# A change to a kernel

A Trainium2 kernel in raw Bass. Each change is traced through the code before it is run; then its result is given, and at the end why.

## The inputs

From the reference program:

~~~python
kernel_name = 'mk_perceiver_d1_seqx_r4_ab7ae9'
~~~

The reference program's inputs, by name, type and shape:

~~~text
x: float32 [1, 128, 256]
ctx_1024: float32 [1, 12544, 256]
L0_xattn_W: float32 [256, 256]
L0_xattn_b: float32 [256]
L0_attn_proj_w: float32 [256, 768]
L0_attn_proj_b: float32 [768]
L0_attn_filter_time: float32 [2, 1, 512, 256]
L0_ffn_norm_g: float32 [256]
L0_ffn_norm_b: float32 [256]
L0_ffn_slot_g: float32 [256]
L0_ffn_slot_b: float32 [256]
L0_ffn_scale: float32 [1]
L0_ffn_slot_embeds: float32 [16, 64, 256]
L0_ffn_Wg: float32 [16, 256, 512]
L0_ffn_bg: float32 [16, 512]
L0_ffn_Wu: float32 [16, 256, 512]
L0_ffn_bu: float32 [16, 512]
L0_ffn_Wd: float32 [16, 512, 256]
L0_ffn_bd: float32 [16, 256]
~~~

## The kernel

This version passes the check below. Parts that the changes do not touch are left out, as marked.

~~~python
import concourse.bass as bass
from concourse import mybir
from contextlib import ExitStack
def perceiver_kernel(nc, x, ctx_in, xattn_W, proj_w, proj_b, filter_time, norm_g, norm_b,
                     scale, slot_embeds, Wg, Wu, Wd, biases, columns, tables, out):
    fp32 = mybir.dt.float32
    fp32r = mybir.dt.float32r
    ALU = mybir.AluOpType
    ACT = mybir.ActivationFunctionType
    AX = mybir.AxisListType
    P = 128
    D = x.shape[2]
    DK = D // P
# ... lines 14 to 16 left out
    GROUPS = -(-TILES // GT)
    LAST = GROUPS - 1
    LAST_T = TILES - LAST * GT
    RING = 4
    LOOPS = (GROUPS - 5) // RING
    FIRST = 3
    ORDER = filter_time.shape[0]
    E, SL = slot_embeds.shape[0], slot_embeds.shape[1]
    F = Wg.shape[2]
    FC = F // P
    PAIRS = E * SL // P
    SLOTS = E * SL
    WSLOTS = 6
    EARLY = 2
    BSLOTS = 3
    PIECES = ((0, 1), (1, 4), (4, 8))
# ... lines 33 to 38 left out
    with st:
        def sem(name):
            return st.enter_context(nc.semaphore(name))
        def sb(name, shape, dt=fp32, where=st):
            return where.enter_context(nc.sbuf_tensor(name, shape, dt))
        bank = [st.enter_context(nc.psum_tensor(f"bank{i}", [P, 512], fp32)) for i in range(8)]
        tab = sb("tab", [P, 5, P])
        ident, dft_c, dft_s, inv_c, inv_s = (tab[:, i, :] for i in range(5))
        x_sb = sb("x_sb", [P, D])
        x1 = sb("x1", [P, D])
        x2 = sb("x2", [P, D])
        xh = sb("xh", [P, D])
        xhT = sb("xhT", [P, DK, P])
        xn = sb("xn", [P, D])
        xnT = sb("xnT", [P, DK, P])
        stat6 = sb("stat6", [P, 6])
        mv = sb("mv", [P, 2])
        rstd = sb("rstd", [P, 1])
        neg_half = sb("neg_half", [P, PAIRS])
        zero = sb("zero", [P, 1])
        col = sb("col", [P, 5, DK])
        scale_b = sb("scale_b", [P, 1])
        g_row = sb("g_row", [P, 2, D])
# ... lines 62 to 64 left out
        linv = sb("linv", [P, 1])
        O = sb("O", [P, D + 2])
        slots_or_se = sb("slots_or_se", [P, DK * SLOTS])
        se = slots_or_se[:, :].rearrange("p (j d) -> p j d", d=D)
        slotsT = slots_or_se[:, :].rearrange("p (k s) -> p k s", k=DK)
        se_stat = sb("se_stat", [P, PAIRS, 6])
        se_mv = sb("se_mv", [P, PAIRS, 2])
        se_rstd = sb("se_rstd", [P, PAIRS])
        y_sum, l_eps = negm[:, 0:1], alpha[:, 0:1]
        spare = se_stat[:, :, :].rearrange("p j s -> p (j s)")
        se_shift, stat12 = spare[:, 0:PAIRS], spare[:, PAIRS:PAIRS + 12]
        mid = ExitStack()
        pw = sb("pw", [P, DK, 3 * D], fp32, mid)
        pb = sb("pb", [P, 3 * D], fp32, mid)
        filt = sb("filt", [P, ORDER, D], fp32, mid)
        spec = sb("spec", [P, ORDER, 3, D], fp32, mid)
        seT = sb("seT", [P, DK, SLOTS], fp32, mid)
# ... lines 82 to 87 left out
        bias = sb("bias", [P, BSLOTS, 2 * F + D])
# ... lines 89 to 96 left out
        WW = sb("WW", [P, DK, D + 1], fp32, pre)
# ... lines 98 to 107 left out
        ffn = ExitStack()
        late_gu = [sb(f"late_gu{i}", [P, 2, 2, DK, F], fp32, ffn) for i in range(EARLY, WSLOTS - 1)] + [last_gu]
        late_d = [sb(f"late_d{i}", [P, 2, FC, D], fp32, ffn) for i in range(EARLY, WSLOTS - 1)] + [last_d]
        dT = sb("dT", [P, PAIRS, P], fp32, ffn)
        combT = dT
        disp = sb("disp", [P, P], fp32, ffn)
        disp_hi = sb("disp_hi", [P, 4 * P], fp32r, ffn)
        disp_lo = sb("disp_lo", [P, 4 * P], fp32r, ffn)
        xn_hi = sb("xn_hi", [P, D], fp32r, ffn)
        xn_lo = sb("xn_lo", [P, D], fp32r, ffn)
        comb = sb("comb", [P, SLOTS], fp32, ffn)
        cmax = sb("cmax", [P, PAIRS], fp32, ffn)
        csum = sb("csum", [P, PAIRS], fp32, ffn)
# ... lines 121 to 133 stand in the diff
        hidT = sb("hidT", [P, FC, P], fp32, ffn)
        ffn.close()
        ld_ident = sem("ld_ident")
        ld_x, ld_W, ld_tab, ld_scale = sem("ld_x"), sem("ld_W"), sem("ld_tab"), sem("ld_scale")
        ld_se, ld_col, ld_row, ld_filt = sem("ld_se"), sem("ld_col"), sem("ld_row"), sem("ld_filt")
# ... lines 139 to 147 left out
        var_rdy, rstd_rdy = sem("var_rdy"), sem("rstd_rdy")
# ... lines 149 to 152 left out
        q_ps, qhi_rdy, q_rdy = sem("q_ps"), sem("qhi_rdy"), sem("q_rdy")
        s0_ps, s0_rdy = sem("s0_ps"), sem("s0_rdy")
# ... lines 155 to 160 stand in the diff
        score_ps, negm_rdy = sem("score_ps"), sem("negm_rdy")
        prob_rdy, alpha_rdy = sem("prob_rdy"), sem("alpha_rdy")
        pT_ps, pThi_rdy, pTlo_rdy = sem("pT_ps"), sem("pThi_rdy"), sem("pTlo_rdy")
        chi_rdy, chi2_rdy, clo_rdy = sem("chi_rdy"), sem("chi2_rdy"), sem("clo_rdy")
        pv_ps, O_upd, one_set, l_rdy = (sem("pv_ps"), sem("O_upd"), sem("one_set"),
# ... lines 166 to 177 stand in the diff
        gate_ps, up_ps, gate_rdy, up_rdy = sem("gate_ps"), sem("up_ps"), sem("gate_rdy"), sem("up_rdy")
        gelu_rdy, hid_rdy, hidT_ps, hidT_rdy = (sem("gelu_rdy"), sem("hid_rdy"), sem("hidT_ps"),
# ... lines 180 to 225 left out
        def cols(h):
            return slice(h * P, (h + 1) * P)
        block = st.enter_context(nc.Block())
        @block.sync
        def _(sp):
            sp.dma_start(x_sb[:, :], x[0, :, :]).then_inc(ld_x, 16)
            sp.dma_start(W_sb[:, :, 0:D], xattn_W.rearrange("(k p) d -> p k d", p=P)).then_inc(ld_W, 16)
# ... lines 233 to 236 left out
            sp.wait_ge(ld_W, 16)
            load_rows(1)
            load_rows(2)
            load_rows(3)
            sp.dma_start(se, slot_embeds.rearrange("(j a) s d -> (a s) j d", a=2)).then_inc(ld_se, 16)
# ... lines 242 to 247 stand in the diff
                    sp.wait_ge(clo_rdy, n * RING + (u + 1))
                    sp.dma_start(raw[:, u, :, :], ctx_v[:, bass.ds(n * (RING * GT) + (RING + u) * GT, GT), :]
                                 ).then_inc(ld_raw[u], 16)
                    if u < 2:
                        sp.dma_start(early_gu[:, u, bass.ds(n, 1), :, :].rearrange("p e k f -> p (e k) f"),
# ... lines 253 to 258 left out
            for g in range(RING * (FEED + 1), GROUPS):
                sp.wait_ge(score_ps, g - RING + 1)
                sp.wait_ge(clo_rdy, g - RING + 1)
                load_rows(g)
                if g == RING * (FEED + 1):
                    sp.dma_start(pw[:, :, :], proj_w.rearrange("(k p) e -> p k e", p=P)).then_inc(ld_pw, 16)
                    sp.dma_start(pb[:, :], proj_b.rearrange("(a n) -> a n", a=1).broadcast_to([P, 3 * D])
                                 ).then_inc(ld_pw, 16)
                if g == RING * (FEED + 1) + 1:
                    for i, v in enumerate((norm_g, norm_b)):
                        sp.dma_start(g_row[:, i, :], v.rearrange("(a n) -> a n", a=1).broadcast_to([P, D])
                                     ).then_inc(ld_row, 16)
# ... lines 271 to 276 left out
            sp.wait_ge(pv_ps, GROUPS)
            load_down(sp, EARLY)
            load_down(sp, EARLY + 1)
            for p in range(EARLY + 2, WSLOTS):
                if p == WSLOTS - 1:
                    sp.wait_ge(z_rdy, 1)
                load_hidden(sp, p)
                if p == WSLOTS - 1:
                    sp.wait_ge(L_ps, len(PIECES))
                load_down(sp, p)
            def reload_hidden(p):
                sp.wait_ge(up_ps, p - WSLOTS + 1)
                load_hidden(sp, p)
            def reload_down(p):
                sp.wait_ge(down_ps, p - WSLOTS + 1)
# ... lines 292 to 295 left out
            for h in range(2):
                sp.wait_ge(res_rdy, h + 1)
# ... lines 298 to 316 stand in the diff
            def square_W(d):
                for e in range(DK):
# ... lines 319 to 327 left out
            def spectrum(o):
                pe.wait_ge(ld_filt, 16)
                pe.wait_ge(ld_tab, 16)
                nc.tensor.matmul(bank[4 + o][:, 0:D], dft_s, filt[:, o, :], start=True, stop=True)
                nc.tensor.matmul(bank[4 + o][:, D:2 * D], dft_c, filt[:, o, :], start=True, stop=True
                                 ).then_inc(spec_ps, 1)
# ... lines 334 to 411 left out
            with pe.Fori(0, LOOPS) as n:
                for u in range(RING):
                    step(n, FIRST + u)
            for i in range(FIRST + RING * LOOPS, GROUPS + 2):
                step(None, i)
# ... lines 417 to 424 stand in the diff
                for h in range(2):
                    last = nc.tensor.matmul(bank[V_BANK[h]][:, 0:P], xhT[:, k, :], pw[:, k, cols(h)],
                                            start=(k == 0), stop=(k == DK - 1))
                    if k == DK - 1:
                        last.then_inc(proj_ps, 1)
            def project(lo, hi, b):
                for k in range(DK):
# ... lines 432 to 448 stand in the diff
                    for i, dft in enumerate((dft_c, dft_s)):
                        last = nc.tensor.matmul(bank[FREQ_BANK[h]][:, cols(i)], dft, vbuf[:, o, cols(h)],
# ... lines 451 to 510 stand in the diff
                last.then_inc(disp_ps, 1)
            def gather(n):
                lo, hi = PIECES[n]
                pe.wait_ge(disp_rdy, n + 1)
                pe.wait_ge(xn_rdy, 1)
                for k in range(DK):
                    b, at = SLOTS_AT[n][k]
# ... lines 518 to 526 left out
            def combine_transpose(half):
                pe.wait_ge(cexp_rdy, half + 1)
                if half == 1:
                    pe.wait_ge(combT_rdy, 1)
                for j in range(4):
# ... lines 532 to 544 stand in the diff
                if p < EARLY:
# ... lines 546 to 553 left out
                last.then_inc(done, 1)
# ... lines 555 to 611 left out
            for p in range(PAIRS + 1):
                if p < PAIRS:
                    if p in (0, 1, 3):
                        pe.wait_ge(slots_rdy, {0: 2, 1: 4, 3: 6}[p])
                    if p >= 2:
# ... lines 617 to 624 stand in the diff
                if p == PAIRS:
# ... lines 626 to 652 left out
        def _(act):
# ... lines 654 to 676 left out
            for k in range(DK):
                act.wait_ge(q_ps, k + 1)
                nc.scalar.activation(q_hi[:, k, :], bank[Q_BANK[k]][:, 0:P], ACT.Identity,
                                     bias=WW[:, k, D:D + 1]).then_inc(qhi_rdy, 1)
            def spectrum(o):
                act.wait_ge(spec_ps, o + 1)
                nc.scalar.activation(spec[:, o, 0:2, :].rearrange("p a d -> p (a d)"), bank[4 + o][:, :], ACT.Copy
                                     ).then_inc(spec_rdy, 1)
                nc.scalar.activation(spec[:, o, 2, :], bank[4 + o][:, 0:D], ACT.Copy, scale=-1.0
                                     ).then_inc(spec_rdy, 1)
# ... lines 687 to 699 left out
            def exps(loop, g, n):
# ... lines 701 to 703 left out
                nc.scalar.activation(prob[:, g % 2, 0:n], nsc[:, g % 2, 0:n], ACT.Exp, scale=-1.0,
                                     bias=negm[:, g % RING:g % RING + 1]).then_inc(prob_rdy, 1)
                nc.scalar.activation(alpha[:, g % RING:g % RING + 1],
                                     negm[:, (g - 1) % RING:(g - 1) % RING + 1], ACT.Exp, scale=-1.0,
                                     bias=negm[:, g % RING:g % RING + 1]).then_inc(alpha_rdy, 1)
# ... lines 709 to 725 left out
            for i in range(2, FIRST):
                step(None, i)
            with act.Fori(0, LOOPS) as n:
                for u in range(RING):
# ... lines 730 to 770 stand in the diff
                last.then_inc(dexp_rdy, 1)
            def copy_slots(n):
                lo, hi = PIECES[n]
                b, at = SLOTS_AT[n][1]
# ... lines 775 to 799 stand in the diff
                    act.wait_ge(rmax_rdy, 1)
                    act.wait_ge(LT_ps, 3)
                    for half in range(2):
                        nc.scalar.activation(comb[:, half * 512:(half + 1) * 512],
                                             comb[:, half * 512:(half + 1) * 512], ACT.Exp, bias=rmax[:, 0:1],
                                             accum_out=rs[:, half:half + 1]).then_inc(cexp_rdy, 1)
# ... lines 806 to 813 left out
                if p == PAIRS - 1:
                    nc.scalar.activation(hidT[:, 0:2, :].rearrange("p c s -> p (c s)"),
                                         bank[LAST_T_BANK[0]][:, 0:2 * P], ACT.Copy).then_inc(hidT_rdy, 1)
# ... lines 817 to 819 left out
                if p >= 1 and p - 1 + BSLOTS < PAIRS:
                    act.wait_ge(eout_rdy, p)
                    load_bias(act, p - 1 + BSLOTS)
        @block.gpsimd
# ... lines 824 to 830 stand in the diff
                nc.gpsimd.tensor_tensor(dst, src, neg_half[:, 0:width], ALU.pow).then_inc(rstd_rdy, 1)
            power(0, rstd[:, 0:1], mv[:, 1:2], 1)
# ... lines 833 to 846 left out
            with pool.Fori(0, LOOPS) as n:
# ... lines 848 to 855 stand in the diff
            count = [0]
            def link(ins):
                count[0] += 1
                ins.then_inc(dve_n, 1)
                dve.wait_ge(dve_n, count[0])
# ... lines 861 to 863 left out
            def norm(n, src, dst, done):
                mean_and_variance(src)
                nc.vector.tensor_scalar(mv[:, 1:2], mv[:, 1:2], EPS, None, ALU.add).then_inc(var_rdy, 1)
                if n == 0:
                    dve.wait_ge(ld_col, 16)
                    nc.vector.tensor_copy(W_sb[:, :, D], col[:, 0, :]).then_inc(bcol_set, 1)
                dve.wait_ge(rstd_rdy, n + 1)
                nc.vector.tensor_scalar(dst, src, mv[:, 0:1], rstd[:, 0:1], ALU.subtract, ALU.mult
                                        ).then_inc(done, 1)
            nc.vector.memset(O[:, :], 0.0).then_inc(idle_set, 1)
            nc.vector.memset(minus[:, :], -1.0).then_inc(minus_set, 1)
            nc.vector.memset(negm[:, RING - 1:RING], BIG)
# ... lines 876 to 902 stand in the diff
                    nc.vector.tensor_tensor(cT_lo[:, g % 2, h, 0:n], bank[h][:, 0:n],
                                            cT_hi[:, g % 2, h, 0:n].bitcast(fp32), ALU.subtract
                                            ).then_inc(cTlo_rdy, 1)
            def running_max(loop, g, n):
# ... lines 907 to 912 left out
                nc.vector.tensor_scalar(nsc[:, g % 2, 0:n], bank[2 + g % 2][:, 0:n], s0[:, 0:1],
                                        negm[:, (g - 1) % RING:(g - 1) % RING + 1], ALU.add, ALU.min,
                                        accum_out=negm[:, r:r + 1]).then_inc(negm_rdy, 1)
            def prob_lo(loop, g, n):
                dve.wait_ge(pThi_rdy, times(loop, g + 1))
                nc.vector.tensor_tensor(pT_lo[:, g % 2, 0:n], bank[4 + g % 2][:, 0:n],
                                        pT_hi[:, g % 2, 0:n].bitcast(fp32), ALU.subtract).then_inc(pTlo_rdy, 1)
# ... lines 920 to 942 left out
            for k in range(DK):
                dve.wait_ge(qhi_rdy, k + 1)
                nc.vector.scalar_tensor_tensor(out=q_lo[:, k, :], in0=bank[Q_BANK[k]][:, 0:P],
                                               scalar=WW[:, k, D:D + 1], in1=q_hi[:, k, :].bitcast(fp32),
                                               op0=ALU.add, op1=ALU.subtract).then_inc(q_rdy, 1)
# ... lines 948 to 950 left out
            dve.wait_ge(s0_rdy, 1)
# ... lines 952 to 971 stand in the diff
            y, total = xn, O[:, D:D + 1]
            link(nc.vector.scalar_tensor_tensor(out=y[:, :], in0=x_sb[:, :], scalar=total, in1=O[:, 0:D],
                                                op0=ALU.mult, op1=ALU.add, accum_out=y_sum))
            for h in range(2):
                nc.vector.tensor_scalar(xh[:, cols(h)], y[:, cols(h)], float(D), y_sum, ALU.mult, ALU.subtract
                                        ).then_inc(xh_rdy, 1)
            link(nc.vector.tensor_scalar(l_eps, total, total, EPS * D * D, ALU.mult, ALU.mult))
# ... lines 979 to 995 stand in the diff
                    for i in range(2):
                        nc.vector.tensor_tensor(prod[:, h, i, :, :],
# ... lines 998 to 1006 stand in the diff
                        nc.vector.tensor_tensor(vbuf[:, o + 1, cols(h)], bank[CONV_BANK[h]][:, 0:P],
# ... lines 1008 to 1016 stand in the diff
                        link(nc.vector.bn_stats(stat12[:, 6 * h:6 * h + 6], x2[:, cols(h)]))
# ... lines 1018 to 1033 stand in the diff
                return nc.vector.tensor_reduce(cmax[:, lo:hi],
                                               bank[LT_BANK[n]][:, 0:(hi - lo) * P].rearrange("p (j n) -> p j n", n=P),
# ... lines 1036 to 1042 stand in the diff
                w = (hi - lo) * P
                dve.wait_ge(disphi_rdy, n)
                nc.vector.tensor_tensor(disp_lo[:, 0:w], bank[DISP_BANK[n]][:, 0:w],
                                        disp_hi[:, 0:w].bitcast(fp32), ALU.subtract).then_inc(disp_rdy, 1)
            def copy_slots(n):
                lo, hi = PIECES[n]
                b, at = SLOTS_AT[n][0]
# ... lines 1050 to 1060 stand in the diff
                                    ).then_inc(xnlo_rdy, 1)
            for p in range(PAIRS + 1):
                if p < PAIRS:
                    dve.wait_ge(ld_bias[p % BSLOTS], 32 * (p // BSLOTS + 1))
# ... lines 1065 to 1076 stand in the diff
                        nc.vector.tensor_reduce(rmax[:, :], comb[:, :], AX.X, ALU.max, negate=True
                                                ).then_inc(rmax_rdy, 1)
# ... lines 1079 to 1081 left out
                    nc.vector.scalar_tensor_tensor(out=up[:, :], in0=bank[UP_BANK[p % 2]][:, :],
                                                   scalar=cinv[:, p:p + 1], in1=bias[:, p % BSLOTS, F:2 * F],
                                                   op0=ALU.mult, op1=ALU.add).then_inc(up_rdy, 1)
# ... lines 1085 to 1090 left out
                    nc.vector.tensor_tensor(hid[:, :], gate[:, p % 2, :], up[:, :], ALU.mult).then_inc(hid_rdy, 1)
                    if p == 0:
                        copy_slots(1)
                        dispatch_max(2).then_inc(cmax_rdy, 1)
# ... lines 1095 to 1128 left out
def kernel(**inputs):
# ... lines 1130 to 1135 left out
    def add(name, a):
        arrays[name] = a
        args.append(nc.dram_tensor(name, a.shape, _mybir.dt.from_np(a.dtype), kind="ExternalInput").ap())
# ... lines 1139 to 1149 left out
~~~

## The check

Each version is built for the chip and then run in the instruction-level simulator with its race detector on. The run must end, and the outputs must be finite and agree with the reference within bounds. A version can fail by a data race, a semaphore race, a deadlock, NaN or inf, wrong values, a read of memory that it has not written, or a refusal by the build. The simulator fills memory that was never written with NaN and refuses most reads of bytes that still belong to an earlier tile.

## Change 1, to the kernel above

~~~diff
--- before.py
+++ after.py
@@ -121,13 +121,17 @@
         cinv = sb("cinv", [P, PAIRS], fp32, ffn)
         rmax = sb("rmax", [P, 1], fp32, ffn)
         rs = sb("rs", [P, 4], fp32, ffn)
-        ones_sq = sb("ones_sq", [P, P], fp32, ffn)
-        diag = sb("diag", [P, P], fp32, ffn)
+        bdot = sb("bdot", [P, PAIRS], fp32, ffn)
+        beta = sb("beta", [P, PAIRS], fp32, ffn)
+        b_neg = sb("b_neg", [P, 1], fp32, ffn)
+        b_col = sb("b_col", [P, DK], fp32, ffn)
         conv = ExitStack()
         p_sb = sb("p_sb", [P, 3 * D], fp32, conv)
         vbuf = sb("vbuf", [P, 2, D], fp32, conv)
         prod = sb("prod", [P, 2, 2, 2, P], fp32, conv)
         conv.close()
+        b_row, junk = p_sb[:, 0:D], p_sb[:, D:2 * D]
+        rows_dram = nc.dram_tensor("rows_dram", (SLOTS + D,), fp32, kind="Internal").ap()
         gate = sb("gate", [P, 2, F], fp32, ffn)
         up = sb("up", [P, F], fp32, ffn)
         hid = sb("hid", [P, F], fp32, ffn)
@@ -155,6 +159,12 @@
         stat_rdy = sem("stat_rdy")
         se_rdy, seT_ps, seT_rdy = sem("se_rdy"), sem("seT_ps"), sem("seT_rdy")
         gs_rdy = sem("gs_rdy")
+        bcol_rdy, st_brow, ld_brow = sem("bcol_rdy"), sem("st_brow"), sem("ld_brow")
+        bdot_rdy, beta_rdy, st_beta, ld_beta = sem("bdot_rdy"), sem("beta_rdy"), sem("st_beta"), sem("ld_beta")
+        sum_rdy, p2s_rdy, p2_rdy = sem("sum_rdy"), sem("p2s_rdy"), sem("p2_rdy")
+        linv_rdy, x1_rdy = sem("linv_rdy"), sem("x1_rdy")
+        xc_rdy = [sem(f"xc_rdy{k}") for k in range(DK)]
+        xcT_rdy = [sem(f"xcT_rdy{k}") for k in range(DK)]
         shift_rdy, hidT2_rdy = sem("shift_rdy"), sem("hidT2_rdy")
         spec_ps, spec_rdy = sem("spec_ps"), sem("spec_rdy")
         cT_ps, cThi_rdy, cTlo_rdy = sem("cT_ps"), sem("cThi_rdy"), sem("cTlo_rdy")
@@ -166,12 +176,11 @@
                                          sem("l_rdy"))
         proj_ps, v_rdy, freq_ps = sem("proj_ps"), sem("v_rdy"), sem("freq_ps")
         prod_rdy, conv_ps = sem("prod_rdy"), sem("conv_ps")
-        z_rdy, zT_ps, xn_rdy, xnT_rdy = sem("z_rdy"), sem("zT_ps"), sem("xn_rdy"), sem("xnT_rdy")
-        L_ps, L_rdy, LT_ps, LT_rdy = sem("L_ps"), sem("L_rdy"), sem("LT_ps"), sem("LT_rdy")
+        z_rdy, xcT_ps, xn_rdy = sem("z_rdy"), sem("xcT_ps"), sem("xn_rdy")
+        L_ps, L_rdy, LT_ps = sem("L_ps"), sem("L_rdy"), sem("LT_ps")
         cmax_rdy, dexp_rdy = sem("cmax_rdy"), sem("dexp_rdy")
         disp_ps, disp_rdy, disphi_rdy = sem("disp_ps"), sem("disp_rdy"), sem("disphi_rdy")
         xnhi_rdy, xnlo_rdy = sem("xnhi_rdy"), sem("xnlo_rdy")
-        sq_set, diag_rdy, shift_ps, dsum_ps = sem("sq_set"), sem("diag_rdy"), sem("shift_ps"), sem("dsum_ps")
         slots_ps, slots_rdy = sem("slots_ps"), sem("slots_rdy")
         rmax_rdy, cexp_rdy = sem("rmax_rdy"), sem("cexp_rdy")
         combT_ps, combT_rdy = sem("combT_ps"), sem("combT_rdy")
@@ -242,6 +251,12 @@
             sp.dma_start(filt[:, :, :], filter_time[:, 0, 0:P, :].rearrange("o t d -> t o d")
                          ).then_inc(ld_filt, 16)
             sp.dma_start(tab[:, 1:5, :], tables[:, 1:5, :]).then_inc(ld_tab, 16)
+            sp.wait_ge(bcol_rdy, 1)
+            sp.dma_start(rows_dram[SLOTS:SLOTS + D].rearrange("(k p) -> p k", p=P), b_col[:, :],
+                         allow_slow_non_contiguous=True).then_inc(st_brow, 16)
+            sp.wait_ge(st_brow, 16)
+            sp.dma_start(b_row, rows_dram[SLOTS:SLOTS + D].rearrange("(a n) -> a n", a=1).broadcast_to([P, D])
+                         ).then_inc(ld_brow, 16)
             with sp.Fori(0, FEED) as n:
                 for u in range(RING):
                     sp.wait_ge(score_ps, n * RING + (u + 1))
@@ -298,19 +313,21 @@
                 sp.dma_start(out[0, :, cols(h)], x1[:, cols(h)]).then_inc(st_out, 16)
             sp.wait_ge(st_out, 32)
         LT_BANK = (6, 7, 1)
-        L_BANK = (1, 4, 0)
-        DISP_BANK = (None, 3, 0)
+        L_BANK = (3, 4, 0)
+        DISP_BANK = (2, 3, 0)
         SLOTS_AT = (((1, 0), (5, 0)), ((4, 0), (5, 0)), ((7, 0), (0, 0)))
         UP_BANK = (2, 0)
-        SE_BANK = (6, 4, 2, 6)
+        SE_BANK = (7, 2, 0, 2)
+        SE_PIECE = ((0, 0), (1, 0), (0, 1), (1, 1))
+        XC_BANK = (7, 1)
         V_BANK, FREQ_BANK, CONV_BANK = (2, 0), (4, 1), (5, 3)
         MIX_BANK = (1, 5)
         LAST_T_BANK, LAST_DOWN_BANK = (3, 0), (4, 6)
         @block.tensor
         def _(pe):
-            def keep_busy(n):
+            def keep_busy(n, b=0):
                 for _ in range(n):
-                    nc.tensor.transpose(bank[0][:, 0:P], ident, ident)
+                    nc.tensor.transpose(bank[b][:, 0:P], ident, ident)
             pe.wait_ge(idle_set, 1)
             for _ in range(3):
                 nc.tensor.matmul(bank[7][:, 0:D], O[:, 0:P], O[:, 0:D], start=True, stop=True)
@@ -417,8 +434,17 @@
             pe.wait_ge(pTlo_rdy, GROUPS)
             for o in range(ORDER):
                 spectrum(o)
-            keep_busy(1)
             transpose_xh(pe, 1)
+            def transpose_slots(n):
+                k, half = SE_PIECE[n]
+                pe.wait_ge(se_rdy, 4 * (half + 1))
+                if n == 3:
+                    pe.wait_ge(seT_rdy, 2)
+                for j in range(4):
+                    last = nc.tensor.transpose(bank[SE_BANK[n]][:, j * P:(j + 1) * P],
+                                               se[:, 4 * half + j, k * P:(k + 1) * P], ident)
+                last.then_inc(seT_ps, 1)
+            transpose_slots(0)
             pe.wait_ge(ld_pw, 32)
             for k in range(DK):
                 pe.wait_ge(xhT_rdy, k + 2)
@@ -432,17 +458,8 @@
                     last = nc.tensor.matmul(bank[b][:, 0:hi - lo], xhT[:, k, :], pw[:, k, lo:hi],
                                             start=(k == 0), stop=(k == DK - 1))
                 last.then_inc(proj_ps, 1)
-            def transpose_slots(n):
-                k, half = n // 2, n % 2
-                pe.wait_ge(se_rdy, 4 * (half + 1))
-                if n == 3:
-                    pe.wait_ge(seT_rdy, 1)
-                for j in range(4):
-                    last = nc.tensor.transpose(bank[SE_BANK[n]][:, j * P:(j + 1) * P],
-                                               se[:, 4 * half + j, k * P:(k + 1) * P], ident)
-                last.then_inc(seT_ps, 1)
             project(D, 2 * D, 6)
-            pe.wait_ge(spec_rdy, 2 * ORDER)
+            pe.wait_ge(spec_rdy, 2)
             for o in range(ORDER):
                 for h in range(2):
                     pe.wait_ge(v_rdy, 2 * o + h + 1)
@@ -451,60 +468,43 @@
                                                 start=True, stop=True)
                     last.then_inc(freq_ps, 1)
                 if o == 0:
+                    pe.wait_ge(seT_rdy, 1)
                     project(2 * D, 3 * D, 7)
+                    pe.wait_ge(spec_rdy, 2 * ORDER)
+                else:
+                    transpose_slots(1)
+                    transpose_slots(2)
                 for h in range(2):
+                    pe.wait_ge(sum_rdy, 2 * o + h + 1)
                     for i, inv in enumerate((inv_s, inv_c)):
-                        pe.wait_ge(prod_rdy, 4 * o + 2 * h + i + 1)
-                        for j in range(2):
-                            last = nc.tensor.matmul(bank[CONV_BANK[h]][:, 0:P], inv, prod[:, h, i, j, :],
-                                                    start=(i == 0 and j == 0), stop=(i == 1 and j == 1))
+                        last = nc.tensor.matmul(bank[CONV_BANK[h]][:, 0:P], inv, prod[:, h, i, 0, :],
+                                                start=(i == 0), stop=(i == 1))
                     last.then_inc(conv_ps, 1)
-            for n in range(4):
-                transpose_slots(n)
-            keep_busy(6)
-            pe.wait_ge(z_rdy, 1)
+            transpose_slots(3)
+            keep_busy(4, 4)
             for k in range(DK):
-                last = nc.tensor.transpose(bank[(7, 1)[k]][:, k * P:(k + 1) * P], xh[:, k * P:(k + 1) * P], ident)
-            last.then_inc(zT_ps, 1)
-            keep_busy(4)
-            pe.wait_ge(xnT_rdy, DK)
-            pe.wait_ge(seT_rdy, 4)
-            def logits(n, chunks=range(DK)):
+                pe.wait_ge(xc_rdy[k], 1)
+                nc.tensor.transpose(bank[XC_BANK[k]][:, 0:P], x_sb[:, cols(k)], ident).then_inc(xcT_ps, 1)
+            keep_busy(2, 4)
+            def logits(n, chunks=range(DK), part=None):
                 lo, hi = PIECES[n]
+                lo, hi = (lo * P, hi * P) if part is None else (lo * P + part * 2 * P, lo * P + (part + 1) * 2 * P)
+                at = lo - PIECES[n][0] * P
                 for k in chunks:
-                    last = nc.tensor.matmul(bank[L_BANK[n]][:, 0:(hi - lo) * P], xnT[:, k, :],
-                                            seT[:, k, lo * P:hi * P], start=(k == 0), stop=(k == DK - 1))
-                if k == DK - 1:
+                    last = nc.tensor.matmul(bank[L_BANK[n]][:, at:at + hi - lo], xnT[:, k, :],
+                                            seT[:, k, lo:hi], start=(k == 0), stop=(k == DK - 1))
+                if k == DK - 1 and part != 0:
                     last.then_inc(L_ps, 1)
-            def transposed_logits():
-                for k in range(DK):
-                    last = nc.tensor.matmul(bank[LT_BANK[0]][:, 0:P], seT[:, k, 0:P], xnT[:, k, :],
-                                            start=(k == 0), stop=(k == DK - 1))
-                last.then_inc(LT_ps, 1)
-            def first_logits():
-                for k in range(DK):
-                    nc.tensor.matmul(bank[3][:, 0:P], xnT[:, k, :], seT[:, k, 0:P], start=(k == 0), stop=False)
-            def shift_logits():
-                pe.wait_ge(sq_set, 1)
-                pe.wait_ge(diag_rdy, 1)
-                nc.tensor.matmul(bank[3][:, 0:P], ones_sq[:, :], diag[:, :], start=False, stop=True
-                                 ).then_inc(shift_ps, 1)
-            def dispatch_sums():
-                nc.tensor.matmul(bank[2][:, 0:1], disp[:, 0:P], ones_sq[:, 0:1], start=True, stop=True
-                                 ).then_inc(dsum_ps, 1)
-            def first_logits_back():
-                pe.wait_ge(LT_rdy, 1)
-                nc.tensor.transpose(bank[L_BANK[0]][:, 0:P], dT[:, 0, :], ident).then_inc(L_ps, 1)
             def transpose_logits(n):
                 lo, hi = PIECES[n]
-                pe.wait_ge(L_rdy, n if n == 1 else len(PIECES))
+                pe.wait_ge(L_rdy, n + 1)
                 for c in range(lo, hi):
                     last = nc.tensor.transpose(bank[LT_BANK[n]][:, (c - lo) * P:(c - lo + 1) * P],
                                                comb[:, c * P:(c + 1) * P], ident)
                 last.then_inc(LT_ps, 1)
             def transpose_dispatch(n):
                 lo, hi = PIECES[n]
-                pe.wait_ge(dexp_rdy, n)
+                pe.wait_ge(dexp_rdy, n + 1)
                 for c in range(lo, hi):
                     last = nc.tensor.transpose(bank[DISP_BANK[n]][:, (c - lo) * P:(c - lo + 1) * P],
                                                dT[:, c, :], ident)
@@ -532,13 +532,17 @@
                     c = 4 * half + j
                     last = nc.tensor.transpose(bank[5][:, j * P:(j + 1) * P], comb[:, c * P:(c + 1) * P], ident)
                 last.then_inc(combT_ps, 1)
-            transposed_logits()
-            first_logits()
+            pe.wait_ge(seT_rdy, 2)
+            for k in range(DK):
+                pe.wait_ge(xcT_rdy[k], 1)
+                logits(0, (k,))
             logits(1, (0,))
-            shift_logits()
+            transpose_logits(0)
             logits(1, (1,))
+            transpose_dispatch(0)
+            pe.wait_ge(seT_rdy, 4)
+            logits(2, (0,), 0)
             gather(0)
-            dispatch_sums()
             transpose_logits(1)
             def hidden_of(p, which, b, done):
                 s = p % WSLOTS
@@ -617,8 +621,8 @@
                         pe.wait_ge(gate_rdy, p - 1)
                     hidden_of(p, 0, (6, 7)[p % 2], gate_ps)
                 if p == 0:
-                    logits(2)
-                    first_logits_back()
+                    logits(2, (1,), 0)
+                    logits(2, range(DK), 1)
                     transpose_dispatch(1)
                 if p == PAIRS:
                     mix_of(PAIRS - 3)
@@ -730,41 +734,54 @@
                     step(n, FIRST + u)
             for i in range(FIRST + RING * LOOPS, GROUPS + 1):
                 step(None, i)
-            spectrum(0)
+            def normalise(tiles):
+                act.wait_ge(shift_rdy, 1)
+                for j in tiles:
+                    nc.scalar.activation(se[:, j, :], se[:, j, :], ACT.Identity, scale=se_rstd[:, j:j + 1],
+                                         bias=se_shift[:, j:j + 1]).then_inc(se_rdy, 1)
+            def slots_evacuated(n):
+                act.wait_ge(gs_rdy, 1)
+                act.wait_ge(seT_ps, n + 1)
+                k, half = SE_PIECE[n]
+                nc.scalar.activation(seT[:, k, half * 512:(half + 1) * 512], bank[SE_BANK[n]][:, :],
+                                     ACT.Identity, scale=col[:, 1, k:k + 1], bias=col[:, 2, k:k + 1]
+                                     ).then_inc(seT_rdy, 1)
+            normalise((0, 1))
+            act.wait_ge(beta_rdy, 1)
+            act.dma_start(rows_dram[0:SLOTS].rearrange("(j p) -> p j", p=P), beta[:, :],
+                          allow_slow_non_contiguous=True).then_inc(st_beta, 16)
+            normalise((2, 3))
             for k in range(DK):
                 act.wait_ge(xhT_ps, k + 2)
                 nc.scalar.activation(xhT[:, k, :], bank[XH_BANK[1][k]][:, 0:P], ACT.Copy).then_inc(xhT_rdy, 1)
+            spectrum(0)
             spectrum(1)
-            act.wait_ge(shift_rdy, 1)
-            for j in range(PAIRS):
-                nc.scalar.activation(se[:, j, :], se[:, j, :], ACT.Identity, scale=se_rstd[:, j:j + 1],
-                                     bias=se_shift[:, j:j + 1]).then_inc(se_rdy, 1)
-            act.wait_ge(gs_rdy, 1)
-            for n in range(4):
-                act.wait_ge(seT_ps, n + 1)
-                k, half = n // 2, n % 2
-                nc.scalar.activation(seT[:, k, half * 512:(half + 1) * 512], bank[SE_BANK[n]][:, :],
-                                     ACT.Identity, scale=col[:, 1, k:k + 1], bias=col[:, 2, k:k + 1]
-                                     ).then_inc(seT_rdy, 1)
-            act.wait_ge(zT_ps, 1)
-            k = 1
-            nc.scalar.activation(xnT[:, k, :], bank[1][:, k * P:(k + 1) * P], ACT.Identity,
-                                 scale=col[:, 3, k:k + 1], bias=col[:, 4, k:k + 1]).then_inc(xnT_rdy, 1)
-            act.wait_ge(xn_rdy, 1)
-            nc.scalar.activation(xn_hi[:, :], xn[:, :], ACT.Copy).then_inc(xnhi_rdy, 1)
+            slots_evacuated(0)
+            act.wait_ge(st_beta, 16)
+            act.dma_start(comb[:, :], rows_dram[0:SLOTS].rearrange("(a n) -> a n", a=1).broadcast_to([P, SLOTS])
+                          ).then_inc(ld_beta, 16)
+            act.wait_ge(rstd_rdy, 3)
+            act.wait_ge(proj_ps, 4)
+            nc.scalar.activation(p_sb[:, 2 * D:3 * D], bank[7][:, 0:D], ACT.Identity, scale=rstd[:, 0:1]
+                                 ).then_inc(p2s_rdy, 1)
+            normalise((4, 5, 6, 7))
+            act.wait_ge(linv_rdy, 1)
+            nc.scalar.activation(x1[:, :], xn[:, :], ACT.Identity, scale=linv[:, 0:1]).then_inc(x1_rdy, 1)
+            for n in range(1, 4):
+                slots_evacuated(n)
+            act.wait_ge(var_rdy, 4)
+            nc.scalar.activation(x_sb[:, cols(1)], x2[:, cols(1)], ACT.Identity, scale=-1.0, bias=mv[:, 0:1]
+                                 ).then_inc(xc_rdy[1], 1)
+            act.wait_ge(xcT_ps, 2)
+            nc.scalar.activation(xnT[:, 1, :], bank[XC_BANK[1]][:, 0:P], ACT.Copy, scale=-1.0).then_inc(xcT_rdy[1], 1)
             def dispatch_hi(n):
                 lo, hi = PIECES[n]
-                act.wait_ge(disp_ps, n)
+                act.wait_ge(disp_ps, n + 1)
                 nc.scalar.activation(disp_hi[:, 0:(hi - lo) * P], bank[DISP_BANK[n]][:, 0:(hi - lo) * P], ACT.Copy
                                      ).then_inc(disphi_rdy, 1)
-            def copy_logits(done, n):
-                lo, hi = PIECES[n]
-                act.wait_ge(L_ps, done + 1)
-                nc.scalar.activation(comb[:, lo * P:hi * P], bank[L_BANK[n]][:, 0:(hi - lo) * P], ACT.Copy
-                                     ).then_inc(L_rdy, 1)
             def exp_dispatch(n):
                 lo, hi = PIECES[n]
-                act.wait_ge(cmax_rdy, n)
+                act.wait_ge(cmax_rdy, n + 1)
                 for c in range(lo, hi):
                     last = nc.scalar.activation(dT[:, c, :], bank[LT_BANK[n]][:, (c - lo) * P:(c - lo + 1) * P],
                                                 ACT.Exp, bias=cmax[:, c:c + 1], accum_out=csum[:, c:c + 1])
@@ -775,25 +792,23 @@
                 act.wait_ge(slots_ps, 2 * n + 2)
                 nc.scalar.activation(slotsT[:, 1, lo * P:hi * P], bank[b][:, at:at + (hi - lo) * P], ACT.Copy
                                      ).then_inc(slots_rdy, 1)
-            act.wait_ge(diag_rdy, 1)
-            nc.scalar.activation(dT[:, 0, :], bank[LT_BANK[0]][:, 0:P], ACT.Copy).then_inc(LT_rdy, 1)
-            act.wait_ge(shift_ps, 1)
-            nc.scalar.activation(disp[:, 0:P], bank[3][:, 0:P], ACT.Exp).then_inc(disp_rdy, 1)
-            copy_logits(0, 1)
+            exp_dispatch(0)
+            act.wait_ge(disp_ps, 1)
+            nc.scalar.activation(disp[:, 0:P], bank[DISP_BANK[0]][:, 0:P], ACT.Copy).then_inc(disp_rdy, 1)
             copy_slots(0)
+            act.wait_ge(xn_rdy, 1)
+            nc.scalar.activation(xn_hi[:, :], xn[:, :], ACT.Copy).then_inc(xnhi_rdy, 1)
             exp_dispatch(1)
             def combine_copy(half):
                 act.wait_ge(combT_ps, half + 1)
-                act.wait_ge(disp_ps, 2)
+                act.wait_ge(disp_ps, 3)
                 nc.scalar.activation(combT[:, 4 * half:4 * half + 4, :].rearrange("p j n -> p (j n)"),
                                      bank[5][:, :], ACT.Copy).then_inc(combT_rdy, 1)
             for p in range(PAIRS):
                 act.wait_ge(gate_rdy, p + 1)
                 nc.scalar.activation(gate[:, p % 2, :], gate[:, p % 2, :], ACT.Gelu).then_inc(gelu_rdy, 1)
                 if p == 0:
-                    copy_logits(1, 2)
                     dispatch_hi(1)
-                    copy_logits(2, 0)
                     copy_slots(1)
                 if p == 1:
                     exp_dispatch(2)
@@ -824,7 +839,6 @@
         def _(pool):
             nc.gpsimd.memset(neg_half[:, :], -0.5).then_inc(const_set, 1)
             nc.gpsimd.memset(zero[:, :], 0.0).then_inc(const_set, 1)
-            nc.gpsimd.memset(ones_sq[:, :], 1.0).then_inc(sq_set, 1)
             pool.wait_ge(const_set, 2)
             def power(n, dst, src, width):
                 pool.wait_ge(var_rdy, n + 1)
@@ -848,8 +862,19 @@
                 for u in range(RING):
                     split_ctx(n, RING + u, u, GT)
             split_ctx(None, LAST, LAST % RING, LAST_T)
-            power(1, rstd[:, 0:1], mv[:, 1:2], 1)
-            power(2, se_rstd[:, :], se_mv[:, :, 1], PAIRS)
+            power(1, se_rstd[:, :], se_mv[:, :, 1], PAIRS)
+            power(2, rstd[:, 0:1], mv[:, 1:2], 1)
+            def spectral_sum(o, h):
+                pool.wait_ge(prod_rdy, 4 * o + 2 * h + 2)
+                nc.gpsimd.tensor_tensor(prod[:, h, :, 0, :], prod[:, h, :, 0, :], prod[:, h, :, 1, :], ALU.add
+                                        ).then_inc(sum_rdy, 1)
+            spectral_sum(0, 0)
+            spectral_sum(0, 1)
+            pool.wait_ge(p2s_rdy, 1)
+            nc.gpsimd.tensor_tensor(p_sb[:, 2 * D:3 * D], p_sb[:, 2 * D:3 * D], pb[:, 2 * D:3 * D], ALU.add
+                                    ).then_inc(p2_rdy, 1)
+            spectral_sum(1, 0)
+            spectral_sum(1, 1)
             power(3, rstd[:, 0:1], mv[:, 1:2], 1)
         @block.vector
         def _(dve):
@@ -876,27 +901,46 @@
             nc.vector.memset(c_hi[:, :, :, D:D + 2].bitcast(fp32), 1.0).then_inc(one_set, 1)
             dve.wait_ge(ld_x, 16)
             norm(0, x_sb[:, :], xh[:, :], xh_rdy)
+            def slot_columns():
+                dve.wait_ge(ld_scale, 16)
+                link(nc.vector.tensor_scalar(col[:, 1:3, :], col[:, 1:3, :], scale_b[:, 0:1], None, ALU.mult))
+                nc.vector.tensor_tensor(b_col[:, :], col[:, 1, :], col[:, 4, :], ALU.mult).then_inc(bcol_rdy, 1)
+                dve.wait_ge(bcol_rdy, 1)
+                for i in (1, 2):
+                    last = nc.vector.tensor_tensor(col[:, i, :], col[:, i, :], col[:, 3, :], ALU.mult)
+                last.then_inc(gs_rdy, 1)
+            slot_columns()
             dve.wait_ge(xhT_ps, 1)
             nc.vector.tensor_copy(xhT[:, :, :].rearrange("p k t -> p (k t)"), bank[XH_BANK[0]][:, 0:D]).then_inc(xhT_rdy, 1)
             dve.wait_ge(WW_ps, 2)
             nc.vector.tensor_scalar(WW[:, 1, :], bank[7][:, 0:D + 1], -1.0, None, ALU.mult).then_inc(WW_rdy, 1)
             def slot_stats(loop, j):
-                if loop is None:
-                    nc.vector.bn_stats(se_stat[:, j, :], se[:, j, :]).then_inc(stat_rdy, 1)
-                else:
-                    nc.vector.bn_stats(se_stat[:, bass.ds(loop + j, 1), :].rearrange("p j s -> p (j s)"),
-                                       se[:, bass.ds(loop + j, 1), :].rearrange("p j d -> p (j d)")
-                                       ).then_inc(stat_rdy, 1)
+                nc.vector.bn_stats(se_stat[:, bass.ds(loop + j, 1), :].rearrange("p j s -> p (j s)"),
+                                   se[:, bass.ds(loop + j, 1), :].rearrange("p j d -> p (j d)")
+                                   ).then_inc(stat_rdy, 1)
+            def slot_dot(loop, j):
+                dve.wait_ge(bdot_rdy, loop * 2 + (1 if j == 0 else 2))
+                nc.vector.scalar_tensor_tensor(out=junk, in0=se[:, bass.ds(loop + j, 1), :].rearrange("p j d -> p (j d)"),
+                                               scalar=1.0, in1=b_row, op0=ALU.mult, op1=ALU.mult,
+                                               accum_out=bdot[:, bass.ds(loop + j, 1)]).then_inc(bdot_rdy, 1)
+            def row_sum():
+                dve.wait_ge(ld_brow, 16)
+                nc.vector.tensor_scalar(junk, b_row, -1.0, 0.0, ALU.mult, ALU.add, accum_out=b_neg[:, 0:1]
+                                        ).then_inc(bdot_rdy, 1)
             def slot_variance():
-                dve.wait_ge(stat_rdy, PAIRS)
+                dve.wait_ge(stat_rdy, 2 * LOOPS)
                 for j in range(PAIRS):
                     last = nc.vector.bn_aggr(se_mv[:, j, :], se_stat[:, j, :])
                 link(last)
                 nc.vector.tensor_scalar(se_mv[:, :, 1], se_mv[:, :, 1], EPS, None, ALU.add).then_inc(var_rdy, 1)
             def slot_shift():
-                dve.wait_ge(rstd_rdy, 3)
+                dve.wait_ge(rstd_rdy, 2)
                 nc.vector.scalar_tensor_tensor(out=se_shift, in0=se_mv[:, :, 0], scalar=-1.0, in1=se_rstd[:, :],
                                                op0=ALU.mult, op1=ALU.mult).then_inc(shift_rdy, 1)
+                dve.wait_ge(bdot_rdy, 2 * LOOPS + 1)
+                link(nc.vector.scalar_tensor_tensor(out=beta[:, :], in0=se_mv[:, :, 0], scalar=b_neg[:, 0:1],
+                                                    in1=bdot[:, :], op0=ALU.mult, op1=ALU.add))
+                nc.vector.tensor_tensor(beta[:, :], beta[:, :], se_rstd[:, :], ALU.mult).then_inc(beta_rdy, 1)
             def ctx_lo(loop, g, n):
                 for h in range(DK):
                     dve.wait_ge(cThi_rdy, twice(loop, 2 * g + h + 1))
@@ -952,20 +996,19 @@
             running_max(None, 0, GT * P)
             for i in range(1, FIRST):
                 step(None, i)
-            dve.wait_ge(ld_scale, 16)
-            for i in (1, 2):
-                last = nc.vector.tensor_scalar(col[:, i, :], col[:, i, :], scale_b[:, 0:1], None, ALU.mult)
-            last.then_inc(gs_rdy, 1)
             dve.wait_ge(ld_se, 16)
+            row_sum()
             with dve.Fori(0, LOOPS) as n:
                 for u in range(RING):
                     step(n, FIRST + u)
-                    if u == 0:
-                        slot_stats(n, 0)
+                    if u < 2:
+                        slot_stats(n, 3 * u)
+                    else:
+                        slot_dot(n, 3 * (u - 2))
+            slot_variance()
             for i in range(FIRST + RING * LOOPS, GROUPS + 2):
                 step(None, i)
-                if i < FIRST + RING * LOOPS + PAIRS - LOOPS:
-                    slot_stats(None, i - FIRST - RING * LOOPS + LOOPS)
+            slot_shift()
             update_output(None, LAST - 1)
             update_output(None, LAST)
             dve.wait_ge(O_upd, GROUPS)
@@ -979,17 +1022,14 @@
             dve.wait_ge(xh_rdy, 3)
             mean_and_variance(xh[:, :])
             nc.vector.tensor_tensor(mv[:, 1:2], mv[:, 1:2], l_eps, ALU.add).then_inc(var_rdy, 1)
-            slot_variance()
             def projected(dst, b, lo, n):
                 return nc.vector.scalar_tensor_tensor(out=dst, in0=bank[b][:, 0:n], scalar=rstd[:, 0:1],
                                                       in1=pb[:, lo:lo + n], op0=ALU.mult, op1=ALU.add)
             dve.wait_ge(ld_pw, 32)
-            dve.wait_ge(rstd_rdy, 2)
+            dve.wait_ge(rstd_rdy, 3)
             for h in range(2):
                 dve.wait_ge(proj_ps, h + 1)
                 projected(vbuf[:, 0, cols(h)], V_BANK[h], h * P, P).then_inc(v_rdy, 1)
-            dve.wait_ge(proj_ps, 3)
-            link(projected(p_sb[:, D:2 * D], 6, D, D))
             for o in range(ORDER):
                 for h in range(2):
                     dve.wait_ge(freq_ps, 2 * o + h + 1)
@@ -998,9 +1038,8 @@
                                                 bank[FREQ_BANK[h]][:, 0:2 * P].rearrange("p (j d) -> p j d", j=2),
                                                 spec[:, o, i:i + 2, cols(h)], ALU.mult).then_inc(prod_rdy, 1)
                 if o == 0:
-                    dve.wait_ge(proj_ps, 4)
-                    link(projected(p_sb[:, 2 * D:3 * D], 7, 2 * D, D))
-                    slot_shift()
+                    dve.wait_ge(proj_ps, 3)
+                    link(projected(p_sb[:, D:2 * D], 6, D, D))
                 for h in range(2):
                     dve.wait_ge(conv_ps, 2 * o + h + 1)
                     if o + 1 < ORDER:
@@ -1008,9 +1047,10 @@
                                                 p_sb[:, (o + 1) * D + h * P:(o + 1) * D + (h + 1) * P], ALU.mult
                                                 ).then_inc(v_rdy, 1)
                         if h == 0:
-                            link(nc.vector.reciprocal(linv[:, :], total))
-                            link(nc.vector.tensor_scalar(x1[:, :], y[:, :], linv[:, 0:1], None, ALU.mult))
+                            nc.vector.reciprocal(linv[:, :], total).then_inc(linv_rdy, 1)
                     else:
+                        dve.wait_ge(p2_rdy, 1)
+                        dve.wait_ge(x1_rdy, 1)
                         link(nc.vector.tensor_tensor(xn[:, cols(h)], bank[CONV_BANK[h]][:, 0:P],
                                                      p_sb[:, (o + 1) * D + h * P:(o + 1) * D + (h + 1) * P], ALU.mult))
                         link(nc.vector.tensor_tensor(x2[:, cols(h)], x1[:, cols(h)], xn[:, cols(h)], ALU.add))
@@ -1018,16 +1058,20 @@
             link(nc.vector.bn_aggr(mv[:, :], stat12))
             nc.vector.tensor_scalar(mv[:, 1:2], mv[:, 1:2], 1.0 + EPS, EPS * EPS, ALU.mult, ALU.add
                                     ).then_inc(var_rdy, 1)
+            nc.vector.tensor_scalar(x_sb[:, cols(0)], x2[:, cols(0)], mv[:, 0:1], None, ALU.subtract
+                                    ).then_inc(xc_rdy[0], 1)
+            dve.wait_ge(xcT_ps, 1)
+            nc.vector.tensor_copy(xnT[:, 0, :], bank[XC_BANK[0]][:, 0:P]).then_inc(xcT_rdy[0], 1)
             dve.wait_ge(rstd_rdy, 4)
             nc.vector.tensor_scalar(xh[:, :], x2[:, :], mv[:, 0:1], rstd[:, 0:1], ALU.subtract, ALU.mult
                                     ).then_inc(z_rdy, 1)
-            dve.wait_ge(ld_row, 32)
-            dve.wait_ge(z_rdy, 1)
-            dve.wait_ge(zT_ps, 1)
-            nc.vector.tensor_scalar(xnT[:, 0, :], bank[7][:, 0:P], col[:, 3, 0:1], col[:, 4, 0:1],
-                                    ALU.mult, ALU.add).then_inc(xnT_rdy, 1)
-            link(nc.vector.tensor_tensor(xn[:, :], xh[:, :], g_row[:, 0, :], ALU.mult))
-            nc.vector.tensor_tensor(xn[:, :], xn[:, :], g_row[:, 1, :], ALU.add).then_inc(xn_rdy, 1)
+            def finish_logits(n):
+                lo, hi = PIECES[n]
+                dve.wait_ge(L_ps, n + 1)
+                dve.wait_ge(ld_beta, 16)
+                nc.vector.scalar_tensor_tensor(out=comb[:, lo * P:hi * P], in0=bank[L_BANK[n]][:, 0:(hi - lo) * P],
+                                               scalar=rstd[:, 0:1], in1=comb[:, lo * P:hi * P],
+                                               op0=ALU.mult, op1=ALU.add).then_inc(L_rdy, 1)
             def dispatch_max(n):
                 lo, hi = PIECES[n]
                 dve.wait_ge(LT_ps, n + 1)
@@ -1036,7 +1080,7 @@
                                                AX.X, ALU.max, negate=True)
             def inverse_sums(n):
                 lo, hi = PIECES[n]
-                dve.wait_ge(dexp_rdy, n)
+                dve.wait_ge(dexp_rdy, n + 1)
                 link(nc.vector.reciprocal(cinv[:, lo:hi], csum[:, lo:hi]))
             def dispatch_lo(n):
                 lo, hi = PIECES[n]
@@ -1050,11 +1094,14 @@
                 dve.wait_ge(slots_ps, 2 * n + 1)
                 nc.vector.tensor_copy(slotsT[:, 0, lo * P:hi * P], bank[b][:, at:at + (hi - lo) * P]
                                       ).then_inc(slots_rdy, 1)
-            link(dispatch_max(0))
-            nc.vector.tensor_scalar(diag[:, :], ident, cmax[:, 0:1], None, ALU.mult).then_inc(diag_rdy, 1)
+            finish_logits(0)
+            dve.wait_ge(ld_row, 32)
+            dve.wait_ge(z_rdy, 1)
+            link(nc.vector.tensor_tensor(xn[:, :], xh[:, :], g_row[:, 0, :], ALU.mult))
+            dispatch_max(0).then_inc(cmax_rdy, 1)
+            nc.vector.tensor_tensor(xn[:, :], xn[:, :], g_row[:, 1, :], ALU.add).then_inc(xn_rdy, 1)
+            finish_logits(1)
             copy_slots(0)
-            dve.wait_ge(dsum_ps, 1)
-            link(nc.vector.reciprocal(cinv[:, 0:1], bank[2][:, 0:1]))
             dispatch_max(1).then_inc(cmax_rdy, 1)
             dve.wait_ge(xnhi_rdy, 1)
             nc.vector.tensor_tensor(xn_lo[:, :], xn[:, :], xn_hi[:, :].bitcast(fp32), ALU.subtract
@@ -1065,12 +1112,13 @@
                     dve.wait_ge(gate_ps, p + 1)
                     if p >= 2:
                         dve.wait_ge(hid_rdy, p - 1)
-                    if p in (1, 4):
-                        inverse_sums({1: 1, 4: 2}[p])
+                    if p in (0, 1, 4):
+                        inverse_sums({0: 0, 1: 1, 4: 2}[p])
                     nc.vector.scalar_tensor_tensor(out=gate[:, p % 2, :], in0=bank[(6, 7)[p % 2]][:, :],
                                                    scalar=cinv[:, p:p + 1], in1=bias[:, p % BSLOTS, 0:F],
                                                    op0=ALU.mult, op1=ALU.add).then_inc(gate_rdy, 1)
                     if p == 0:
+                        finish_logits(2)
                         dispatch_lo(1)
                     if p == 1:
                         dve.wait_ge(L_rdy, 3)
~~~

### Trace

1. Hunks in order.
 - Allocation: `ones_sq` and `diag` leave the `ffn` stack; `bdot`, `beta`, `b_neg`, `b_col` enter. `b_row`, `junk` alias `p_sb`; `rows_dram` is DRAM scratch.
 - Semaphores: new ones for bias row, beta, sums, p2, linv, x1, xc; several removed.
 - SP: stores `b_col`, reloads it broadcast as `b_row`.
 - Banks: `L_BANK`, `DISP_BANK`, `SE_BANK` change; `XC_BANK=(7,1)`.
 - PE: slot transposes are spread out, convolution takes summed products, logits use centred x, `logits(2)` is split in two column parts.
 - ACT: normalise split, beta store and load, p2 scaling, x1, xc chunk 1.
 - Pool: power order swapped, spectral sums, p2 bias add.
 - DVE: `slot_columns`, `slot_dot`, `row_sum`, `finish_logits`, renumbered counts.

2. Do the new early-written tiles overlap live attention buffers? `bdot` and its followers sit in `ffn`, which appears to overlay the context buffers. The old kernel ran `nc.gpsimd.memset(ones_sq[:, :], 1.0)` at the start and read `ones_sq` only in the late logits and dispatch sums, so its offset was untouched throughout. `bdot` takes that offset and `p_sb` follows above it. The layout lines 98 to 107 are left out; a stack layout makes everything above that offset free too. `comb` lies lower, but its beta load is issued after `act.wait_ge(xhT_ps, k + 2)`, which follows `xh_rdy` and `dve.wait_ge(O_upd, GROUPS)`, so attention has finished.

3. Slot coverage. `slot_stats(n, 3 * u)` covers j = n and n+3; `slot_dot` the same. Eight pairs are covered only if LOOPS is 5: 0..4 and 3..7, 3 and 4 done twice with equal values. With LOOPS 4, j = 7 would stay unwritten. The value is left out (lines 14 to 16). The old tail needed GROUPS-1-4·LOOPS ≥ 8-LOOPS, consistent with 5 but not proof of it. The constant 3 equals PAIRS-LOOPS for 5, and `2 * LOOPS` is used as the count rather than PAIRS. This stays a residual risk.

4. `bdot_rdy`. `row_sum` makes it 1. Trip 0: waits 1, makes 2; waits 2, makes 3. Trip 1 waits 3 and 4. The last trip with five ends at 11 = 2·5+1, which `slot_shift` awaits. All increments are DVE's, so `junk` rewrites are ordered.

5. Bias row. `link` orders the scale; `b_col` is computed, `dve.wait_ge(bcol_rdy, 1)` holds the overwrite of `col[:, 1]`. SP waits `bcol_rdy`, stores, waits `st_brow` 16, reloads, and DVE waits `ld_brow` 16. The Trainium skill requires such a completion wait between dependent DMAs. SP's added wait depends only on early loads and the first norm. Where `ld_scale` is issued is left out.

6. Algebra. `seT` becomes (normalised·col1+col2)·scale·g, and `xnT` is centred x2. The product times rstd plus `beta` lacks only the sum of b·col2·scale, one constant over slots and tokens; both softmaxes cancel it. `beta` is (bdot − mean·sum b)·rstd, with `b_neg` already negative. Chunk 1 is negated on ACT and negated back by `scale=-1.0`. For `slot_dot` the accumulator must add although `op1` is mult; the Trainium skill does not say which reduction is used, and the old call with `op1=ALU.add` does not distinguish. A second small risk.

7. Variance numbering. `var_rdy`: first norm 1, slots 2, l-norm 3, final 4. Pool powers now match: `se_rstd` second, `rstd` third. Slot shift waits 2, projection 3, final 4. Could pool's fourth power overwrite `rstd` while ACT scales p2? `pool.wait_ge(p2s_rdy, 1)` precedes it.

8. Deadlock check. PE `transpose_slots(0)` needs `se_rdy` 4. ACT gives it before waiting for `xhT_ps`, needing `shift_rdy` and `beta_rdy`, which DVE issues before the final updates. `project(2D,3D)` needs `seT_rdy` 1, after ACT's `spectrum(1)`, whose matmuls were issued earlier. ACT then waits `proj_ps` 4; PE reaches it after v 1 and 2. Conv o=0 needs sums 1 and 2 from pool, which wait only on products; then `linv_rdy`, `x1_rdy`, `p2_rdy` follow. No cycle.

9. Product reuse. DVE rewrites `prod` at o=1 after `conv_ps` 2, so PE and pool have finished with it. The pool add uses SBUF only. `pb` is ordered for pool through `p2s_rdy`, ACT, `proj_ps`, and PE's `ld_pw` wait. `xn` still holds y while ACT forms `x1`; `dve.wait_ge(x1_rdy, 1)` precedes the overwrite.

10. Banks.
 - Bank 7: slots piece 0, evacuated at `seT_rdy` 1 before the projection; ACT's p2 read ends before xc chunk 0 through `p2_rdy`. `XH_BANK[1]` is left out; if it held 7, piece 0 would collide.
 - Banks 2 and 0: V was read before `v_rdy` 1 and 2; piece 3 on bank 2 waits `seT_rdy` 2.
 - `spec_rdy` 2 frees bank 4 for frequencies; `spec_rdy` 4 precedes conv on bank 5.
 - `keep_busy(4, 4)` follows `sum_rdy` 4, hence DVE's product reads of bank 4.
 - `transpose_dispatch(0)` on bank 2 precedes PE's `seT_rdy` 4 wait. Is piece 3 already read? `dexp_rdy` 1 comes from a later ACT instruction, and the Trainium skill gives ScalarE a strict FIFO queue; counts such as `last.then_inc(dexp_rdy, 1)` cover earlier ACT work too.

11. Split accumulation in bank 0. `logits(2, (0,), 0)` starts columns 0..255. Before its second chunk, gather(0) uses banks 1 and 5, the transpose 7, the gate 6. Then part 1 uses `start=True`, clearing bits of the bank but not data, as the Trainium skill's PSUM page states. Part 0 is complete by then, so it survives. `L_ps` totals 3, the last on the final `seT` read, which protects the `last_d` load.

12. Late counts. `disp_ps`, `dexp_rdy`, `cmax_rdy` all gained one and every printed wait gained one. `disphi_rdy` stays 1 and 2. `inverse_sums(0)` runs at p = 0 before `cinv[:, 0:1]` is used. UP on bank 0 at p = 1 awaits `slots_rdy` 4, behind `disp_rdy` 2, issued by DVE after `finish_logits(2)`.

13. DVE order near the logits: `finish_logits(0)`, xn product, max, xn sum, `finish_logits(1)`, then `copy_slots(0)`. Gather(0) needs `xn_rdy` and `disp_rdy` 1, both earlier or on ACT. `rstd` and `ld_beta` are awaited before `comb` is rewritten.

14. No printed fault survives. Unseen values (LOOPS, `XH_BANK[1]`, the issue point of `ld_scale`) and the accumulator's reduction are the residue. The riskiest new access is the early use of `p_sb` and `bdot` during attention, closed by the old start-of-kernel memset of `ones_sq` at that offset. Forecast: it passes.

Verdict before the run: it passes the check (chance of passing: 77 in 100).

### Result

The version passed the check.

## Why change 1 passed

A near version failed with a data race:

~~~text
RaceCondition: Single-core race (core 0)
WRITE(p_sb) without proper synchronization with prior op WRITE(p_sb) which is DVE instruction #51, but this WRITE is only synchronized with DVE instructions through #50.
[cut]
~~~

From that version to this one:

~~~diff
--- before.py
+++ after.py
@@ -916,11 +916,9 @@
             nc.vector.tensor_scalar(WW[:, 1, :], bank[7][:, 0:D + 1], -1.0, None, ALU.mult).then_inc(WW_rdy, 1)
             def slot_stats(loop, j):
-                if loop is None:
-                    nc.vector.bn_stats(se_stat[:, j, :], se[:, j, :]).then_inc(stat_rdy, 1)
-                else:
-                    nc.vector.bn_stats(se_stat[:, bass.ds(loop + j, 1), :].rearrange("p j s -> p (j s)"),
-                                       se[:, bass.ds(loop + j, 1), :].rearrange("p j d -> p (j d)")
-                                       ).then_inc(stat_rdy, 1)
+                nc.vector.bn_stats(se_stat[:, bass.ds(loop + j, 1), :].rearrange("p j s -> p (j s)"),
+                                   se[:, bass.ds(loop + j, 1), :].rearrange("p j d -> p (j d)")
+                                   ).then_inc(stat_rdy, 1)
             def slot_dot(loop, j):
+                dve.wait_ge(bdot_rdy, loop * 2 + (1 if j == 0 else 2))
                 nc.vector.scalar_tensor_tensor(out=junk, in0=se[:, bass.ds(loop + j, 1), :].rearrange("p j d -> p (j d)"),
                                                scalar=1.0, in1=b_row, op0=ALU.mult, op1=ALU.mult,
~~~

The easiest place to break is `junk`, a slice of `p_sb` that `row_sum` and every `slot_dot` write as a throw-away output. Successive writes hit the same bytes, so each must be ordered after the last.

The line that keeps it right is `dve.wait_ge(bdot_rdy, loop * 2 + (1 if j == 0 else 2))`. `row_sum` raises `bdot_rdy` to 1. Trip 0 then waits for 1 and 2, trip 1 for 3 and 4. Each wait equals the number of earlier `junk` writes, and only DVE increments the semaphore.

The near version lacked that wait; its one other difference is that it still had the `if loop is None` branch in `slot_stats`, which does not touch `p_sb`. Its message reports a `WRITE(p_sb)` not synchronised with a prior `WRITE(p_sb)`, DVE instruction #51, while synchronised through #50. The pair is likely two successive `slot_dot` writes; the message does not name the source lines. The increments on `bdot_rdy` and the final wait in `slot_shift` did not help, since neither stands between the writes.

The deciding rule comes from the message: same-engine program order alone does not order two overlapping writes by Vector instructions. The Bass rule that same-engine waits are often required agrees. Nothing in the printed code reads `junk`, so harm on a chip is doubtful (not run).

The trace in hindsight. The forecast was right. Step 4 decided it: it counted `bdot_rdy` through the trips and concluded that "`junk` rewrites are ordered", which is the risk the near run exposed. Step 2, and step 14's closing of it, rest on a guess about the left-out layout: the old memset of `ones_sq` covers 512 bytes per partition, while `b_row` and `junk` together take 2048, so it alone does not vouch for them. Step 3 rested on the unprinted LOOPS and step 10 on the unprinted `XH_BANK[1]`. The pass leaves no failing overlap, unwritten pair or bank collision there in the checked run, and it is consistent with step 6's assumption that the accumulator adds when `op1` is mult; it does not settle that point, since the values of `norm_b` are not printed and a zero `norm_b` would make `beta` zero under either reduction.

To carry over. When an added loop of Vector instructions writes a discarded output into one shared scratch slice, check that each write waits on a semaphore count that includes the previous write, the one before the loop included, or that an explicit drain stands between the two; a single wait after the loop does not order them.
